# A change to a kernel

A Trainium2 kernel in Tile for eight cores. Each change is traced through the code before it is run; then its result is given, and at the end why.

## The inputs

From the reference program:

~~~python
kernel_name = 'mk_seq_postln_d1_jaxref_r8_22d9c9'
_drawn_inputs = setup_float32
def setup_float32(seed: int=0):
    np.random.seed(seed)
    _w = jnp.asarray
    def _L0_attn_setup():
        import jax, jax.numpy as jnp
        import numpy as np
        B, S, E, H, Dh = (2, 256, 128, 16, 64)
        key = jax.random.key(0)
        ks = jax.random.split(key, 8)
        w = 0.02
        return {'x': jax.random.normal(ks[0], (B, S, E), jnp.float32), 'Wq': jax.random.normal(ks[1], (H, Dh, E), jnp.float32) * w, 'bq': jax.random.normal(ks[2], (H, Dh), jnp.float32) * w, 'Wk': jax.random.normal(ks[3], (H, Dh, E), jnp.float32) * w, 'bk': jax.random.normal(ks[4], (H, Dh), jnp.float32) * w, 'Wv': jax.random.normal(ks[5], (H, Dh, E), jnp.float32) * w, 'bv': jax.random.normal(ks[6], (H, Dh), jnp.float32) * w, 'proj': jax.random.normal(ks[7], (H * Dh, E), jnp.float32) * w}
    _L0_attn_in = _L0_attn_setup()
    def _L0_ffn_setup():
        import jax, jax.numpy as jnp
        import numpy as np
        B, S, H = (2, 128, 128)
        E, I = (16, 64)
        TOP_K = 2
        N_SHARED = 2
        SCALE = 1.0
        IS = I * N_SHARED
        key = jax.random.key(0)
        ks = jax.random.split(key, 8)
        sd = 0.02
        return {'hidden_states': jax.random.normal(ks[0], (B, S, H), jnp.float32), 'gate_w': jax.random.normal(ks[1], (E, H), jnp.float32) * sd, 'w_gate': jax.random.normal(ks[2], (E, H, I), jnp.float32) * sd, 'w_up': jax.random.normal(ks[3], (E, H, I), jnp.float32) * sd, 'w_down': jax.random.normal(ks[4], (E, I, H), jnp.float32) * sd, 'ws_gate': jax.random.normal(ks[5], (H, IS), jnp.float32) * sd, 'ws_up': jax.random.normal(ks[6], (H, IS), jnp.float32) * sd, 'ws_down': jax.random.normal(ks[7], (IS, H), jnp.float32) * sd}
    _L0_ffn_in = _L0_ffn_setup()
    _d = {'L0_attn_x': _L0_attn_in['x'], 'L0_attn_Wq': _L0_attn_in['Wq'], 'L0_attn_bq': _L0_attn_in['bq'], 'L0_attn_Wk': _L0_attn_in['Wk'], 'L0_attn_bk': _L0_attn_in['bk'], 'L0_attn_Wv': _L0_attn_in['Wv'], 'L0_attn_bv': _L0_attn_in['bv'], 'L0_attn_proj': _L0_attn_in['proj'], 'L0_ffn_gate_w': _L0_ffn_in['gate_w'], 'L0_ffn_w_gate': _L0_ffn_in['w_gate'], 'L0_ffn_w_up': _L0_ffn_in['w_up'], 'L0_ffn_w_down': _L0_ffn_in['w_down'], 'L0_ffn_ws_gate': _L0_ffn_in['ws_gate'], 'L0_ffn_ws_up': _L0_ffn_in['ws_up'], 'L0_ffn_ws_down': _L0_ffn_in['ws_down']}
    _x0 = _d['L0_attn_x']
    _d['L0_attn_x'] = jax.random.normal(jax.random.fold_in(jax.random.key(0), 1), (4, 1024, 128), dtype=_x0.dtype)
    del _x0
    return _d
def setup_float32(seed=0):
    import zlib
    import numpy as np
    out = dict(_drawn_inputs(seed))
    spreads = {}
    factors = {'L0_attn_Wq': 8.0,
     'L0_attn_bq': 8.0,
     'L0_attn_Wk': 8.0,
     'L0_attn_bk': 8.0,
     'L0_attn_Wv': 8.0,
     'L0_attn_bv': 8.0,
     'L0_attn_proj': 8.0,
     'L0_ffn_gate_w': 8.0,
     'L0_ffn_w_gate': 8.0,
     'L0_ffn_w_up': 8.0,
     'L0_ffn_w_down': 8.0,
     'L0_ffn_ws_gate': 8.0,
     'L0_ffn_ws_up': 8.0,
     'L0_ffn_ws_down': 8.0}
    for name, (base, spread) in spreads.items():
        noise = np.random.default_rng([zlib.crc32(name.encode()), seed]).standard_normal(out[name].shape)
        drawn = base * np.exp(spread * noise) if base else spread * noise
        out[name] = jnp.asarray(drawn.astype(out[name].dtype))
    for name, factor in factors.items():
        out[name] = (out[name] * factor).astype(out[name].dtype)
    return out
def setup_inputs():
    return {k: jnp.asarray(v).astype(jnp.bfloat16) for k, v in setup_float32(0).items()}
~~~

## The kernel

This version passes the check below.

~~~python
import numpy as np
import concourse.bass as bass
import concourse.tile as tile
from concourse import mybir
F32 = mybir.dt.float32
BF = mybir.dt.bfloat16
ALU = mybir.AluOpType
ACTF = mybir.ActivationFunctionType
def input_shard_spec():
    return {
        "L0_attn_x": (("core_a", "core_b"), None, None),
        "L0_attn_Wq": ("hbm", None, None),
        "L0_attn_Wk": ("hbm", None, None),
        "L0_attn_Wv": ("hbm", None, None),
        "L0_attn_bq": ("hbm", None),
        "L0_attn_bv": ("hbm", None),
    }
def kernel(tc, ins, outs):
    nc = tc.nc
    out = outs[0]
    x = ins["L0_attn_x"]
    sel_np = np.zeros((128, 9, 128), np.float32)
    for c in range(8):
        sel_np[2 * c, c, 0:64] = 1.0
        sel_np[2 * c + 1, c, 64:128] = 1.0
    sel_np[16, 8, :] = 1.0
    sel_dr = nc.inline_tensor(sel_np, name="sel_c")
    with (
        tc.tile_pool(name="const", bufs=1) as cp,
        tc.tile_pool(name="work", bufs=2) as wp,
        tc.tile_pool(name="pp", bufs=6) as pp,
        tc.psum_pool(name="ps_s", bufs=2) as ps_s,
        tc.psum_pool(name="ps_o", bufs=2) as ps_o,
        tc.psum_pool(name="ps_m", bufs=2) as ps_m,
    ):
        x_sb = cp.tile([128, 8, 128], BF, name="x_sb")
        wq = cp.tile([64, 8, 128], BF, name="wq")
        wk = cp.tile([64, 8, 128], BF, name="wk")
        wv = cp.tile([128, 4, 128], BF, name="wv")
        bq = cp.tile([64, 8], BF, name="bq")
        bv = cp.tile([128, 4], BF, name="bv")
        ident_f = cp.tile([128, 128], F32, name="ident_f")
        ident = cp.tile([128, 128], BF, name="ident")
        xres = cp.tile([128, 4, 128], BF, name="xres")
        projd = cp.tile([128, 16, 128], BF, name="projd")
        gw = cp.tile([16, 128], BF, name="gw")
        wg = cp.tile([128, 9, 128], BF, name="wg")
        wu = cp.tile([128, 9, 128], BF, name="wu")
        wd = cp.tile([128, 9, 128], BF, name="wd")
        nc.gpsimd.memset(ident_f[:], 1.0)
        nc.gpsimd.affine_select(
            out=ident[:], in_=ident_f[:], pattern=[[-1, 128]], compare_op=ALU.is_equal,
            fill=0.0, base=0, channel_multiplier=1,
        )
        nc.sync.dma_start(out=x_sb[:], in_=x[0].rearrange("(k p) e -> p k e", p=128))
        nc.scalar.dma_start(out=wq[:], in_=ins["L0_attn_Wq"].rearrange("h d e -> d h e"))
        nc.scalar.dma_start(out=wk[:], in_=ins["L0_attn_Wk"].rearrange("h d e -> d h e"))
        nc.sync.dma_start(
            out=wv[:], in_=ins["L0_attn_Wv"].rearrange("(c two) d e -> (two d) c e", two=2)
        )
        nc.sync.dma_start(out=bq[:], in_=ins["L0_attn_bq"].rearrange("h d -> d h"))
        nc.sync.dma_start(
            out=bv[:], in_=ins["L0_attn_bv"].rearrange("(c two) d -> (two d) c", two=2)
        )
        pid = nc.sync.partition_id()
        hh = pid % 2
        nc.sync.dma_start(
            out=xres[:], in_=x[0][bass.ds(hh * 512, 512), :].rearrange("(k p) e -> p k e", p=128)
        )
        pr = ins["L0_attn_proj"].rearrange("(r d) e -> d r e", d=64)
        nc.sync.dma_start(out=projd[0:64], in_=pr)
        nc.sync.dma_start(out=projd[64:128], in_=pr)
        nc.sync.dma_start(out=gw[:], in_=ins["L0_ffn_gate_w"][:, :])
        for t, a, s in ((wg, "w_gate", "ws_gate"), (wu, "w_up", "ws_up")):
            nc.sync.dma_start(
                out=t[:, 0:8, :].rearrange("h c (e i) -> h (c e) i", e=2),
                in_=ins["L0_ffn_" + a].rearrange("e h i -> h e i"),
            )
            nc.sync.dma_start(out=t[:, 8, :], in_=ins["L0_ffn_" + s][:, :])
        nc.sync.dma_start(
            out=wd[:, 0:8, :],
            in_=ins["L0_ffn_w_down"].rearrange("(c two) i h -> (two i) c h", two=2),
        )
        nc.sync.dma_start(out=wd[:, 8, :], in_=ins["L0_ffn_ws_down"][:, :])
        xT = cp.tile([128, 1024], BF, name="xT")
        xt_ps = ps_m.tile([128, 1024], BF, tag="m", name="xt_ps")
        for k in range(8):
            nc.tensor.transpose(xt_ps[:, k * 128 : (k + 1) * 128], x_sb[:, k, :], ident[:])
        nc.vector.tensor_copy(xT[:, 0:512], xt_ps[:, 0:512])
        nc.scalar.copy(xT[:, 512:1024], xt_ps[:, 512:1024])
        A = cp.tile([128, 8, 128], BF, name="A")
        for half in range(2):
            a_ps = ps_m.tile([128, 4, 128], F32, tag="m", name="a_ps")
            for j in range(4):
                h = half * 4 + j
                nc.tensor.matmul(a_ps[:, j, :], wq[:, h, :], wk[:, h, :], start=True, stop=True)
            if half == 0:
                nc.vector.tensor_copy(A[:, 0:4, :], a_ps[:])
            else:
                nc.scalar.copy(A[:, 4:8, :], a_ps[:])
        gb = cp.tile([128, 8], F32, name="gb")
        gb_ps = ps_m.tile([128, 8], F32, tag="m", name="gb_ps")
        for h in range(8):
            nc.tensor.matmul(gb_ps[:, h : h + 1], wk[:, h, :], bq[:, h : h + 1], start=True, stop=True)
        nc.vector.tensor_copy(gb[:], gb_ps[:])
        wvT = cp.tile([128, 512], BF, name="wvT")
        wv_ps = ps_m.tile([128, 512], BF, tag="m", name="wv_ps")
        for c in range(4):
            nc.tensor.transpose(wv_ps[:, c * 128 : (c + 1) * 128], wv[:, c, :], ident[:])
        nc.vector.tensor_copy(wvT[:], wv_ps[:])
        gwT = cp.tile([128, 16], BF, name="gwT")
        V = cp.tile([128, 8, 8, 66], BF, name="V")
        nc.gpsimd.memset(V[:], 1.0)
        G = cp.tile([128, 8, 1024], BF, name="G")
        zT = cp.tile([128, 4, 16, 64], BF, name="zT")
        rl = cp.tile([128, 4, 8, 2], F32, name="rl")
        eps = cp.tile([128, 1], F32, name="eps")
        nc.gpsimd.memset(eps[:], -0.5)
        sel = cp.tile([128, 9, 128], BF, name="sel")
        nc.gpsimd.dma_start(out=sel[:], in_=sel_dr[:, :, :])
        ces = [cp.tile([128, 128], BF, name=f"ce{i}") for i in range(2)]
        for t in ces:
            nc.gpsimd.memset(t[:], 0.0)
            nc.gpsimd.memset(t[:, 16:17], 0.5)
        def do_G(h):
            for hf in range(2):
                g_ps = ps_m.tile([128, 512], F32, tag="m", name="g_ps")
                nc.tensor.matmul(
                    g_ps[:], A[:, h, :], xT[:, hf * 512 : (hf + 1) * 512], start=True, stop=True
                )
                nc.vector.tensor_scalar_add(
                    G[:, h, hf * 512 : (hf + 1) * 512], g_ps[:], gb[:, h : h + 1]
                )
        def do_V(kt):
            v_ps = ps_m.tile([128, 8, 64], F32, tag="m", name="v_ps")
            nc.tensor.matmul(v_ps[:], xT[:, kt * 128 : (kt + 1) * 128], wvT[:], start=True, stop=True)
            nc.vector.tensor_copy(V[:, kt, :, 0:64], v_ps[:])
        def layernorm_coef(src):
            st6 = wp.tile([128, 6], F32, name="st6")
            mv = wp.tile([128, 2], F32, name="mv")
            ve = wp.tile([128, 1], F32, name="ve")
            rstd = wp.tile([128, 1], F32, name="rstd")
            nc.vector.bn_stats(st6[:], src)
            nc.vector.bn_aggr(mv[:], st6[:])
            nc.vector.tensor_scalar_add(ve[:], mv[:, 1:2], 1e-5)
            nc.gpsimd.tensor_tensor(rstd[:], ve[:], eps[:], op=ALU.pow)
            return mv, rstd
        units = []
        blocks = [(st, kt) for st in range(8) for kt in range(st + 1)]
        for u in range(9):
            units.append(blocks[4 * u : 4 * u + 4])
        recv = [cp.tile([128, 8, 128], BF, name=f"recv{p}") for p in range(4)]
        outsb = [cp.tile([128, 128], BF, name=f"outsb{p}") for p in range(4)]
        def attention(p):
            ptiles = {}
            otile = {}
            def qk_exp(u):
                s_ps = ps_s.tile([128, 2, 512], F32, tag="s", name="s_ps")
                for j, (st, kt) in enumerate(units[u]):
                    for a in range(2):
                        nc.tensor.matmul(
                            s_ps[:, a, j * 128 : (j + 1) * 128],
                            xT[:, kt * 128 : (kt + 1) * 128],
                            G[:, 2 * p + a, st * 128 : (st + 1) * 128],
                            start=True, stop=True,
                        )
                pt = pp.tile([128, 2, 512], BF, tag="p", name="pt")
                nc.scalar.activation(pt[:], s_ps[:], ACTF.Exp, scale=0.125)
                for j, (st, kt) in enumerate(units[u]):
                    if st == kt:
                        sl = pt[:, :, j * 128 : (j + 1) * 128]
                        nc.gpsimd.affine_select(
                            out=sl, in_=sl, pattern=[[0, 2], [1, 128]], compare_op=ALU.is_ge,
                            fill=0.0, base=0, channel_multiplier=-1,
                        )
                ptiles[u] = pt
            def pv(u):
                pt = ptiles.pop(u)
                for j, (st, kt) in enumerate(units[u]):
                    if st % 2 == 0 and kt == 0:
                        otile[st // 2] = ps_o.tile([128, 2, 2, 65], F32, tag="o", name="o_ps")
                    o_ps = otile[st // 2]
                    for a in range(2):
                        nc.tensor.matmul(
                            o_ps[:, st % 2, a, :],
                            pt[:, a, j * 128 : (j + 1) * 128],
                            V[:, kt, 2 * p + a, 0:65],
                            start=(st % 2 == 0 and kt == 0 and a == 0),
                            stop=(st % 2 == 1 and kt == st and a == 1),
                            skip_group_check=True,
                        )
                    if st % 2 == 1 and kt == st:
                        finish(st // 2)
            def finish(q):
                o_ps = otile.pop(q)
                r = rl[:, p, 2 * q : 2 * q + 2, :]
                nc.vector.reciprocal(r, o_ps[:, :, :, 64])
                z = wp.tile([128, 2, 2, 64], BF, name="z")
                nc.vector.tensor_tensor(
                    z[:], o_ps[:, :, :, 0:64],
                    r.unsqueeze(3).to_broadcast([128, 2, 2, 64]), op=ALU.mult,
                )
                zt_ps = ps_m.tile([128, 256], BF, tag="m", name="zt_ps")
                for s in range(2):
                    nc.tensor.transpose(
                        zt_ps[:, s * 128 : (s + 1) * 128],
                        z[:, s, :, :].rearrange("p a d -> p (a d)"), ident[:],
                    )
                nc.vector.tensor_scalar(
                    zT[:, p, :, 16 * q : 16 * q + 16].rearrange("q r i -> q i r"),
                    zt_ps[:].rearrange("q (i r) -> q i r", r=16),
                    bv[:, p : p + 1], 0.125, op0=ALU.add, op1=ALU.mult,
                )
            qk_exp(0)
            for u in range(9):
                if u + 1 < 9:
                    qk_exp(u + 1)
                pv(u)
        def moe(p):
            hp = wp.tile([128, 128], F32, name="hp")
            for a in range(2):
                y_ps = ps_m.tile([128, 128], F32, tag="m", name="y_ps")
                sl = slice(64 * a, 64 * a + 64)
                for r in range(16):
                    nc.tensor.matmul(
                        y_ps[sl, :], zT[sl, p, r, :], projd[sl, r, :],
                        start=(r == 0), stop=(r == 15),
                    )
                nc.vector.tensor_tensor(hp[sl, :], y_ps[sl, :], xres[sl, p, :], op=ALU.add)
            mv, rstd = layernorm_coef(hp[:])
            h = wp.tile([128, 128], F32, name="h")
            hb = wp.tile([128, 128], BF, name="hb")
            nc.vector.tensor_scalar(hb[:], hp[:], mv[:, 0:1], rstd[:], op0=ALU.subtract, op1=ALU.mult)
            nc.vector.tensor_scalar(h[:], hp[:], mv[:, 0:1], rstd[:], op0=ALU.subtract, op1=ALU.mult)
            ht_ps = ps_m.tile([128, 128], BF, tag="m", name="ht_ps")
            nc.tensor.transpose(ht_ps[:], hb[:], ident[:])
            hT = wp.tile([128, 128], BF, name="hT")
            nc.vector.tensor_copy(hT[:], ht_ps[:])
            lg = ps_m.tile([128, 16], F32, tag="m", name="lg")
            nc.tensor.matmul(lg[:], hT[:], gwT[:], start=True, stop=True)
            m8 = wp.tile([128, 8], F32, name="m8")
            nc.vector.max(m8[:], lg[:])
            nm = wp.tile([128, 1], F32, name="nm")
            nc.vector.tensor_scalar_mul(nm[:], m8[:, 0:1], -1.0)
            ex = wp.tile([128, 16], F32, name="ex")
            ssum = wp.tile([128, 1], F32, name="ssum")
            nc.scalar.activation(ex[:], lg[:], ACTF.Exp, bias=nm[:], accum_out=ssum[:])
            msk = wp.tile([128, 16], F32, name="msk")
            nc.vector.scalar_tensor_tensor(
                msk[:], lg[:], m8[:, 1:2], ex[:], op0=ALU.is_ge, op1=ALU.mult
            )
            rs = wp.tile([128, 1], F32, name="rs")
            nc.vector.reciprocal(rs[:], ssum[:])
            ce = ces[p % 2]
            nc.vector.tensor_scalar(ce[:, 0:16], msk[:], rs[:], 0.5, op0=ALU.mult, op1=ALU.mult)
            ct_ps = ps_m.tile([128, 128], BF, tag="m", name="ct_ps")
            nc.tensor.transpose(ct_ps[:], ce[:], ident[:])
            cT = wp.tile([128, 128], BF, name="cT")
            nc.vector.tensor_copy(cT[:], ct_ps[:])
            m3 = wp.tile([128, 9, 128], BF, name="m3")
            for c3 in range(3):
                gp = ps_m.tile([128, 3, 128], F32, tag="m", name="gp")
                for j in range(3):
                    nc.tensor.matmul(gp[:, j, :], wg[:, 3 * c3 + j, :], hT[:], start=True, stop=True)
                up = ps_m.tile([128, 3, 128], F32, tag="m", name="up")
                for j in range(3):
                    nc.tensor.matmul(up[:, j, :], wu[:, 3 * c3 + j, :], hT[:], start=True, stop=True)
                th = wp.tile([128, 3, 128], BF, name="th")
                nc.scalar.activation(th[:], gp[:], ACTF.Tanh, scale=0.5)
                m1 = wp.tile([128, 3, 128], BF, name="m1")
                nc.vector.scalar_tensor_tensor(m1[:], th[:], 1.0, gp[:], op0=ALU.add, op1=ALU.mult)
                m2 = wp.tile([128, 3, 128], BF, name="m2")
                nc.vector.tensor_tensor(m2[:], m1[:], up[:], op=ALU.mult)
                cb = ps_m.tile([128, 3, 128], F32, tag="m", name="cb")
                for j in range(3):
                    c = 3 * c3 + j
                    nc.tensor.matmul(cb[:, j, :], sel[:, c, :], cT[:], start=True, stop=True)
                nc.vector.tensor_tensor(m3[:, 3 * c3 : 3 * c3 + 3, :], m2[:], cb[:], op=ALU.mult)
            f_ps = ps_m.tile([128, 128], F32, tag="m", name="f_ps")
            for c in range(9):
                nc.tensor.matmul(f_ps[:], m3[:, c, :], wd[:, c, :], start=(c == 0), stop=(c == 8))
            o2 = wp.tile([128, 128], F32, name="o2")
            nc.vector.tensor_tensor(o2[:], f_ps[:], h[:], op=ALU.add)
            mv2, rstd2 = layernorm_coef(o2[:])
            nc.vector.tensor_scalar(
                outsb[p][:], o2[:], mv2[:, 0:1], rstd2[:], op0=ALU.subtract, op1=ALU.mult
            )
        do_G(0)
        do_G(1)
        for kt in range(8):
            do_V(kt)
        gw_ps = ps_m.tile([128, 16], BF, tag="m", name="gw_ps")
        nc.tensor.transpose(gw_ps[:], gw[:], ident[0:16, 0:16])
        nc.vector.tensor_copy(gwT[:], gw_ps[:])
        def send(p):
            with tc.collective(
                replica_groups=[list(range(8))], shared_outs=[recv[p][:]], sems=1
            ) as cc:
                (rs_,) = cc.sems
                inc = cc.remote_dma_broadcast_einops(
                    recv[p][:], outsb[p][:], remote_sem=rs_, repeat="R p f -> S p R f"
                )
                cc.wait_inc(rs_, inc, acquire=[recv[p][:]])
            nc.sync.dma_start(
                out=out.rearrange("b s e -> (b s) e").rearrange("(r t q) e -> t q r e", r=8, t=4)[p],
                in_=recv[p][:],
            )
        for p in range(4):
            attention(p)
            if p + 1 < 4:
                do_G(2 * p + 2)
                do_G(2 * p + 3)
            moe(p)
            send(p)
~~~

## The check

Each version is built for the chip and then run in the instruction-level simulator with its race detector on. The run must end, and the outputs must be finite and agree with the reference within bounds. A version can fail by a data race, a semaphore race, a deadlock, NaN or inf, wrong values, a read of memory that it has not written, or a refusal by the build. The simulator fills memory that was never written with NaN and refuses most reads of bytes that still belong to an earlier tile. Tile gives a tile its slot at its first write; tiles of one tag take their slots in the order in which the code first writes them, while other ready work may be reordered; a deadlock over slots is found when the kernel is built.

## Change 1, to the kernel above

~~~diff
--- before.py
+++ after.py
@@ -21,17 +21,18 @@
     x = ins["L0_attn_x"]
     sel_np = np.zeros((128, 9, 128), np.float32)
     for c in range(8):
-        sel_np[2 * c, c, 0:64] = 1.0
-        sel_np[2 * c + 1, c, 64:128] = 1.0
+        sel_np[c, c, 0:64] = 1.0
+        sel_np[8 + c, c, 64:128] = 1.0
     sel_np[16, 8, :] = 1.0
     sel_dr = nc.inline_tensor(sel_np, name="sel_c")
     with (
         tc.tile_pool(name="const", bufs=1) as cp,
         tc.tile_pool(name="work", bufs=2) as wp,
         tc.tile_pool(name="pp", bufs=6) as pp,
-        tc.psum_pool(name="ps_s", bufs=2) as ps_s,
+        tc.psum_pool(name="ps_s", bufs=3) as ps_s,
         tc.psum_pool(name="ps_o", bufs=2) as ps_o,
-        tc.psum_pool(name="ps_m", bufs=2) as ps_m,
+        tc.psum_pool(name="ps_m", bufs=3) as ps_m,
+        tc.manual_schedule(engines={mybir.EngineType.PE, mybir.EngineType.Activation}),
     ):
         x_sb = cp.tile([128, 8, 128], BF, name="x_sb")
         wq = cp.tile([64, 8, 128], BF, name="wq")
@@ -47,18 +48,33 @@
         wg = cp.tile([128, 9, 128], BF, name="wg")
         wu = cp.tile([128, 9, 128], BF, name="wu")
         wd = cp.tile([128, 9, 128], BF, name="wd")
+        sel = cp.tile([128, 9, 128], BF, name="sel")
+        V = cp.tile([128, 8, 8, 66], BF, name="V")
+        gwT = cp.tile([128, 16], BF, name="gwT")
+        G = cp.tile([128, 8, 1024], BF, name="G")
+        zT = cp.tile([128, 4, 16, 64], BF, name="zT")
+        rl = cp.tile([128, 4, 8, 2], F32, name="rl")
+        mhalf = cp.tile([128, 1], F32, name="mhalf")
+        ces = [cp.tile([128, 128], BF, name=f"ce{i}") for i in range(2)]
+        xv = x[0].rearrange("(k p) e -> p k e", p=128)
+        nc.sync.dma_start(out=x_sb[:, 0:4], in_=xv[:, 0:4])
+        nc.scalar.dma_start(out=wq[:], in_=ins["L0_attn_Wq"].rearrange("h d e -> d h e"))
+        nc.scalar.dma_start(out=wk[:], in_=ins["L0_attn_Wk"].rearrange("h d e -> d h e"))
+        nc.sync.dma_start(
+            out=wv[:], in_=ins["L0_attn_Wv"].rearrange("(c two) d e -> (two d) c e", two=2)
+        )
+        nc.sync.dma_start(out=x_sb[:, 4:8], in_=xv[:, 4:8])
+        nc.sync.dma_start(out=bq[:], in_=ins["L0_attn_bq"].rearrange("h d -> d h"))
         nc.gpsimd.memset(ident_f[:], 1.0)
         nc.gpsimd.affine_select(
             out=ident[:], in_=ident_f[:], pattern=[[-1, 128]], compare_op=ALU.is_equal,
             fill=0.0, base=0, channel_multiplier=1,
         )
-        nc.sync.dma_start(out=x_sb[:], in_=x[0].rearrange("(k p) e -> p k e", p=128))
-        nc.scalar.dma_start(out=wq[:], in_=ins["L0_attn_Wq"].rearrange("h d e -> d h e"))
-        nc.scalar.dma_start(out=wk[:], in_=ins["L0_attn_Wk"].rearrange("h d e -> d h e"))
-        nc.sync.dma_start(
-            out=wv[:], in_=ins["L0_attn_Wv"].rearrange("(c two) d e -> (two d) c e", two=2)
-        )
-        nc.sync.dma_start(out=bq[:], in_=ins["L0_attn_bq"].rearrange("h d -> d h"))
+        nc.gpsimd.memset(V[:, :, :, 64:65], 1.0)
+        nc.gpsimd.memset(mhalf[:], -0.5)
+        for t in ces:
+            nc.gpsimd.memset(t[:], 0.0)
+            nc.gpsimd.memset(t[:, 16:17], 0.5)
         nc.sync.dma_start(
             out=bv[:], in_=ins["L0_attn_bv"].rearrange("(c two) d -> (two d) c", two=2)
         )
@@ -70,7 +86,9 @@
         pr = ins["L0_attn_proj"].rearrange("(r d) e -> d r e", d=64)
         nc.sync.dma_start(out=projd[0:64], in_=pr)
         nc.sync.dma_start(out=projd[64:128], in_=pr)
-        nc.sync.dma_start(out=gw[:], in_=ins["L0_ffn_gate_w"][:, :])
+        gwv = ins["L0_ffn_gate_w"].rearrange("(c two) h -> two c h", two=2)
+        for e2 in range(2):
+            nc.sync.dma_start(out=gw[8 * e2 : 8 * e2 + 8, :], in_=gwv[e2])
         for t, a, s in ((wg, "w_gate", "ws_gate"), (wu, "w_up", "ws_up")):
             nc.sync.dma_start(
                 out=t[:, 0:8, :].rearrange("h c (e i) -> h (c e) i", e=2),
@@ -82,59 +100,121 @@
             in_=ins["L0_ffn_w_down"].rearrange("(c two) i h -> (two i) c h", two=2),
         )
         nc.sync.dma_start(out=wd[:, 8, :], in_=ins["L0_ffn_ws_down"][:, :])
+        nc.gpsimd.dma_start(out=sel[:], in_=sel_dr[:, :, :])
         xT = cp.tile([128, 1024], BF, name="xT")
-        xt_ps = ps_m.tile([128, 1024], BF, tag="m", name="xt_ps")
-        for k in range(8):
-            nc.tensor.transpose(xt_ps[:, k * 128 : (k + 1) * 128], x_sb[:, k, :], ident[:])
-        nc.vector.tensor_copy(xT[:, 0:512], xt_ps[:, 0:512])
-        nc.scalar.copy(xT[:, 512:1024], xt_ps[:, 512:1024])
         A = cp.tile([128, 8, 128], BF, name="A")
-        for half in range(2):
+        gb = cp.tile([128, 8], F32, name="gb")
+        wvT = cp.tile([128, 512], BF, name="wvT")
+        def do_xT(half):
+            xt_ps = ps_m.tile([128, 512], BF, tag="m", name="xt_ps")
+            for k in range(4):
+                nc.tensor.transpose(
+                    xt_ps[:, k * 128 : (k + 1) * 128], x_sb[:, 4 * half + k, :], ident[:]
+                )
+            nc.vector.tensor_copy(xT[:, half * 512 : half * 512 + 512], xt_ps[:])
+        def do_A(half):
             a_ps = ps_m.tile([128, 4, 128], F32, tag="m", name="a_ps")
             for j in range(4):
                 h = half * 4 + j
                 nc.tensor.matmul(a_ps[:, j, :], wq[:, h, :], wk[:, h, :], start=True, stop=True)
-            if half == 0:
-                nc.vector.tensor_copy(A[:, 0:4, :], a_ps[:])
-            else:
-                nc.scalar.copy(A[:, 4:8, :], a_ps[:])
-        gb = cp.tile([128, 8], F32, name="gb")
-        gb_ps = ps_m.tile([128, 8], F32, tag="m", name="gb_ps")
-        for h in range(8):
-            nc.tensor.matmul(gb_ps[:, h : h + 1], wk[:, h, :], bq[:, h : h + 1], start=True, stop=True)
-        nc.vector.tensor_copy(gb[:], gb_ps[:])
-        wvT = cp.tile([128, 512], BF, name="wvT")
-        wv_ps = ps_m.tile([128, 512], BF, tag="m", name="wv_ps")
-        for c in range(4):
-            nc.tensor.transpose(wv_ps[:, c * 128 : (c + 1) * 128], wv[:, c, :], ident[:])
-        nc.vector.tensor_copy(wvT[:], wv_ps[:])
-        gwT = cp.tile([128, 16], BF, name="gwT")
-        V = cp.tile([128, 8, 8, 66], BF, name="V")
-        nc.gpsimd.memset(V[:], 1.0)
-        G = cp.tile([128, 8, 1024], BF, name="G")
-        zT = cp.tile([128, 4, 16, 64], BF, name="zT")
-        rl = cp.tile([128, 4, 8, 2], F32, name="rl")
-        eps = cp.tile([128, 1], F32, name="eps")
-        nc.gpsimd.memset(eps[:], -0.5)
-        sel = cp.tile([128, 9, 128], BF, name="sel")
-        nc.gpsimd.dma_start(out=sel[:], in_=sel_dr[:, :, :])
-        ces = [cp.tile([128, 128], BF, name=f"ce{i}") for i in range(2)]
-        for t in ces:
-            nc.gpsimd.memset(t[:], 0.0)
-            nc.gpsimd.memset(t[:, 16:17], 0.5)
-        def do_G(h):
-            for hf in range(2):
-                g_ps = ps_m.tile([128, 512], F32, tag="m", name="g_ps")
+            nc.scalar.copy(A[:, 4 * half : 4 * half + 4, :], a_ps[:])
+        def do_gb():
+            gb_ps = ps_m.tile([128, 8], F32, tag="m", name="gb_ps")
+            for h in range(8):
                 nc.tensor.matmul(
-                    g_ps[:], A[:, h, :], xT[:, hf * 512 : (hf + 1) * 512], start=True, stop=True
-                )
-                nc.vector.tensor_scalar_add(
-                    G[:, h, hf * 512 : (hf + 1) * 512], g_ps[:], gb[:, h : h + 1]
-                )
+                    gb_ps[:, h : h + 1], wk[:, h, :], bq[:, h : h + 1], start=True, stop=True
+                )
+            nc.vector.tensor_copy(gb[:], gb_ps[:])
+        def do_wvT():
+            wv_ps = ps_m.tile([128, 512], BF, tag="m", name="wv_ps")
+            for c in range(4):
+                nc.tensor.transpose(wv_ps[:, c * 128 : (c + 1) * 128], wv[:, c, :], ident[:])
+            nc.vector.tensor_copy(wvT[:], wv_ps[:])
+        def do_gwT():
+            gw_ps = ps_m.tile([128, 16], BF, tag="m", name="gw_ps")
+            nc.tensor.transpose(gw_ps[:], gw[:], ident[0:16, 0:16])
+            nc.vector.tensor_copy(gwT[:], gw_ps[:])
+        def do_G(h, hf):
+            g_ps = ps_m.tile([128, 512], F32, tag="m", name="g_ps")
+            nc.tensor.matmul(
+                g_ps[:], A[:, h, :], xT[:, hf * 512 : (hf + 1) * 512], start=True, stop=True
+            )
+            nc.vector.tensor_scalar_add(
+                G[:, h, hf * 512 : (hf + 1) * 512], g_ps[:], gb[:, h : h + 1]
+            )
         def do_V(kt):
             v_ps = ps_m.tile([128, 8, 64], F32, tag="m", name="v_ps")
             nc.tensor.matmul(v_ps[:], xT[:, kt * 128 : (kt + 1) * 128], wvT[:], start=True, stop=True)
             nc.vector.tensor_copy(V[:, kt, :, 0:64], v_ps[:])
+        blocks = [(st, kt) for st in range(8) for kt in range(st + 1)]
+        units = [
+            (p, a, blocks[4 * g : 4 * g + 4]) for p in range(4) for g in range(9) for a in range(2)
+        ]
+        pts = {}
+        otile = {}
+        pending = []
+        def qk(i):
+            p, a, bl = units[i]
+            s_ps = ps_s.tile([128, 512], F32, tag="s", name="s_ps")
+            for j, (st, kt) in enumerate(bl):
+                nc.tensor.matmul(
+                    s_ps[:, j * 128 : (j + 1) * 128],
+                    xT[:, kt * 128 : (kt + 1) * 128],
+                    G[:, 2 * p + a, st * 128 : (st + 1) * 128],
+                    start=True, stop=True,
+                )
+            pt = pp.tile([128, 512], BF, tag="p", name="pt")
+            nc.scalar.activation(pt[:], s_ps[:], ACTF.Exp, scale=0.125)
+            for j, (st, kt) in enumerate(bl):
+                if st == kt:
+                    sl = pt[:, j * 128 : (j + 1) * 128]
+                    nc.gpsimd.affine_select(
+                        out=sl, in_=sl, pattern=[[1, 128]], compare_op=ALU.is_ge,
+                        fill=0.0, base=0, channel_multiplier=-1,
+                    )
+            pts[i] = pt
+        def pv(i):
+            p, a, bl = units[i]
+            pt = pts.pop(i)
+            for j, (st, kt) in enumerate(bl):
+                q = st // 2
+                if a == 0 and st % 2 == 0 and kt == 0:
+                    otile[p, q] = ps_o.tile([128, 2, 2, 65], F32, tag="o", name="o_ps")
+                o_ps = otile[p, q]
+                nc.tensor.matmul(
+                    o_ps[:, st % 2, a, :],
+                    pt[:, j * 128 : (j + 1) * 128],
+                    V[:, kt, 2 * p + a, 0:65],
+                    start=(st % 2 == 0 and kt == 0 and a == 0),
+                    stop=(st % 2 == 1 and kt == st and a == 1),
+                    skip_group_check=True,
+                )
+                if a == 1 and st % 2 == 1 and kt == st:
+                    finish(p, q)
+        def finish(p, q):
+            o_ps = otile.pop((p, q))
+            r = rl[:, p, 2 * q : 2 * q + 2, :]
+            nc.vector.reciprocal(r, o_ps[:, :, :, 64])
+            z = wp.tile([128, 2, 2, 64], BF, name="z")
+            nc.vector.tensor_tensor(
+                z[:], o_ps[:, :, :, 0:64],
+                r.unsqueeze(3).to_broadcast([128, 2, 2, 64]), op=ALU.mult,
+            )
+            def tr():
+                zt_ps = ps_m.tile([128, 256], BF, tag="m", name="zt_ps")
+                for s in range(2):
+                    nc.tensor.transpose(
+                        zt_ps[:, s * 128 : (s + 1) * 128],
+                        z[:, s, :, :].rearrange("p a d -> p (a d)"), ident[:],
+                    )
+                nc.vector.tensor_scalar(
+                    zT[:, p, :, 16 * q : 16 * q + 16].rearrange("q r i -> q i r"),
+                    zt_ps[:].rearrange("q (i r) -> q i r", r=16),
+                    bv[:, p : p + 1], 0.125, op0=ALU.add, op1=ALU.mult,
+                )
+            pending.append(tr)
+        recv = [cp.tile([128, 8, 128], BF, name=f"recv{p}") for p in range(4)]
+        outsb = [cp.tile([128, 128], BF, name=f"outsb{p}") for p in range(4)]
         def layernorm_coef(src):
             st6 = wp.tile([128, 6], F32, name="st6")
             mv = wp.tile([128, 2], F32, name="mv")
@@ -143,82 +223,15 @@
             nc.vector.bn_stats(st6[:], src)
             nc.vector.bn_aggr(mv[:], st6[:])
             nc.vector.tensor_scalar_add(ve[:], mv[:, 1:2], 1e-5)
-            nc.gpsimd.tensor_tensor(rstd[:], ve[:], eps[:], op=ALU.pow)
+            nc.gpsimd.tensor_tensor(rstd[:], ve[:], mhalf[:], op=ALU.pow)
             return mv, rstd
-        units = []
-        blocks = [(st, kt) for st in range(8) for kt in range(st + 1)]
-        for u in range(9):
-            units.append(blocks[4 * u : 4 * u + 4])
-        recv = [cp.tile([128, 8, 128], BF, name=f"recv{p}") for p in range(4)]
-        outsb = [cp.tile([128, 128], BF, name=f"outsb{p}") for p in range(4)]
-        def attention(p):
-            ptiles = {}
-            otile = {}
-            def qk_exp(u):
-                s_ps = ps_s.tile([128, 2, 512], F32, tag="s", name="s_ps")
-                for j, (st, kt) in enumerate(units[u]):
-                    for a in range(2):
-                        nc.tensor.matmul(
-                            s_ps[:, a, j * 128 : (j + 1) * 128],
-                            xT[:, kt * 128 : (kt + 1) * 128],
-                            G[:, 2 * p + a, st * 128 : (st + 1) * 128],
-                            start=True, stop=True,
-                        )
-                pt = pp.tile([128, 2, 512], BF, tag="p", name="pt")
-                nc.scalar.activation(pt[:], s_ps[:], ACTF.Exp, scale=0.125)
-                for j, (st, kt) in enumerate(units[u]):
-                    if st == kt:
-                        sl = pt[:, :, j * 128 : (j + 1) * 128]
-                        nc.gpsimd.affine_select(
-                            out=sl, in_=sl, pattern=[[0, 2], [1, 128]], compare_op=ALU.is_ge,
-                            fill=0.0, base=0, channel_multiplier=-1,
-                        )
-                ptiles[u] = pt
-            def pv(u):
-                pt = ptiles.pop(u)
-                for j, (st, kt) in enumerate(units[u]):
-                    if st % 2 == 0 and kt == 0:
-                        otile[st // 2] = ps_o.tile([128, 2, 2, 65], F32, tag="o", name="o_ps")
-                    o_ps = otile[st // 2]
-                    for a in range(2):
-                        nc.tensor.matmul(
-                            o_ps[:, st % 2, a, :],
-                            pt[:, a, j * 128 : (j + 1) * 128],
-                            V[:, kt, 2 * p + a, 0:65],
-                            start=(st % 2 == 0 and kt == 0 and a == 0),
-                            stop=(st % 2 == 1 and kt == st and a == 1),
-                            skip_group_check=True,
-                        )
-                    if st % 2 == 1 and kt == st:
-                        finish(st // 2)
-            def finish(q):
-                o_ps = otile.pop(q)
-                r = rl[:, p, 2 * q : 2 * q + 2, :]
-                nc.vector.reciprocal(r, o_ps[:, :, :, 64])
-                z = wp.tile([128, 2, 2, 64], BF, name="z")
-                nc.vector.tensor_tensor(
-                    z[:], o_ps[:, :, :, 0:64],
-                    r.unsqueeze(3).to_broadcast([128, 2, 2, 64]), op=ALU.mult,
-                )
-                zt_ps = ps_m.tile([128, 256], BF, tag="m", name="zt_ps")
-                for s in range(2):
-                    nc.tensor.transpose(
-                        zt_ps[:, s * 128 : (s + 1) * 128],
-                        z[:, s, :, :].rearrange("p a d -> p (a d)"), ident[:],
-                    )
-                nc.vector.tensor_scalar(
-                    zT[:, p, :, 16 * q : 16 * q + 16].rearrange("q r i -> q i r"),
-                    zt_ps[:].rearrange("q (i r) -> q i r", r=16),
-                    bv[:, p : p + 1], 0.125, op0=ALU.add, op1=ALU.mult,
-                )
-            qk_exp(0)
-            for u in range(9):
-                if u + 1 < 9:
-                    qk_exp(u + 1)
-                pv(u)
-        def moe(p):
-            hp = wp.tile([128, 128], F32, name="hp")
-            for a in range(2):
+        class Moe:
+            def __init__(self, p, tail):
+                self.p, self.tail = p, tail
+                self.hp = wp.tile([128, 128], F32, name="hp")
+                self.m3 = wp.tile([128, 9, 128], BF, name="m3")
+            def y(self, a):
+                p = self.p
                 y_ps = ps_m.tile([128, 128], F32, tag="m", name="y_ps")
                 sl = slice(64 * a, 64 * a + 64)
                 for r in range(16):
@@ -226,72 +239,109 @@
                         y_ps[sl, :], zT[sl, p, r, :], projd[sl, r, :],
                         start=(r == 0), stop=(r == 15),
                     )
-                nc.vector.tensor_tensor(hp[sl, :], y_ps[sl, :], xres[sl, p, :], op=ALU.add)
-            mv, rstd = layernorm_coef(hp[:])
-            h = wp.tile([128, 128], F32, name="h")
-            hb = wp.tile([128, 128], BF, name="hb")
-            nc.vector.tensor_scalar(hb[:], hp[:], mv[:, 0:1], rstd[:], op0=ALU.subtract, op1=ALU.mult)
-            nc.vector.tensor_scalar(h[:], hp[:], mv[:, 0:1], rstd[:], op0=ALU.subtract, op1=ALU.mult)
-            ht_ps = ps_m.tile([128, 128], BF, tag="m", name="ht_ps")
-            nc.tensor.transpose(ht_ps[:], hb[:], ident[:])
-            hT = wp.tile([128, 128], BF, name="hT")
-            nc.vector.tensor_copy(hT[:], ht_ps[:])
-            lg = ps_m.tile([128, 16], F32, tag="m", name="lg")
-            nc.tensor.matmul(lg[:], hT[:], gwT[:], start=True, stop=True)
-            m8 = wp.tile([128, 8], F32, name="m8")
-            nc.vector.max(m8[:], lg[:])
-            nm = wp.tile([128, 1], F32, name="nm")
-            nc.vector.tensor_scalar_mul(nm[:], m8[:, 0:1], -1.0)
-            ex = wp.tile([128, 16], F32, name="ex")
-            ssum = wp.tile([128, 1], F32, name="ssum")
-            nc.scalar.activation(ex[:], lg[:], ACTF.Exp, bias=nm[:], accum_out=ssum[:])
-            msk = wp.tile([128, 16], F32, name="msk")
-            nc.vector.scalar_tensor_tensor(
-                msk[:], lg[:], m8[:, 1:2], ex[:], op0=ALU.is_ge, op1=ALU.mult
-            )
-            rs = wp.tile([128, 1], F32, name="rs")
-            nc.vector.reciprocal(rs[:], ssum[:])
-            ce = ces[p % 2]
-            nc.vector.tensor_scalar(ce[:, 0:16], msk[:], rs[:], 0.5, op0=ALU.mult, op1=ALU.mult)
-            ct_ps = ps_m.tile([128, 128], BF, tag="m", name="ct_ps")
-            nc.tensor.transpose(ct_ps[:], ce[:], ident[:])
-            cT = wp.tile([128, 128], BF, name="cT")
-            nc.vector.tensor_copy(cT[:], ct_ps[:])
-            m3 = wp.tile([128, 9, 128], BF, name="m3")
-            for c3 in range(3):
-                gp = ps_m.tile([128, 3, 128], F32, tag="m", name="gp")
-                for j in range(3):
-                    nc.tensor.matmul(gp[:, j, :], wg[:, 3 * c3 + j, :], hT[:], start=True, stop=True)
-                up = ps_m.tile([128, 3, 128], F32, tag="m", name="up")
-                for j in range(3):
-                    nc.tensor.matmul(up[:, j, :], wu[:, 3 * c3 + j, :], hT[:], start=True, stop=True)
-                th = wp.tile([128, 3, 128], BF, name="th")
-                nc.scalar.activation(th[:], gp[:], ACTF.Tanh, scale=0.5)
-                m1 = wp.tile([128, 3, 128], BF, name="m1")
-                nc.vector.scalar_tensor_tensor(m1[:], th[:], 1.0, gp[:], op0=ALU.add, op1=ALU.mult)
-                m2 = wp.tile([128, 3, 128], BF, name="m2")
+                nc.vector.tensor_tensor(self.hp[sl, :], y_ps[sl, :], xres[sl, p, :], op=ALU.add)
+                if a == 1:
+                    mv, rstd = layernorm_coef(self.hp[:])
+                    self.hb = wp.tile([128, 128], BF, name="hb")
+                    nc.vector.tensor_scalar(
+                        self.hb[:], self.hp[:], mv[:, 0:1], rstd[:], op0=ALU.subtract, op1=ALU.mult
+                    )
+                    self.h = wp.tile([128, 128], F32, name="h")
+                    nc.gpsimd.tensor_scalar(
+                        self.h[:], self.hp[:], mv[:, 0:1], rstd[:], op0=ALU.subtract, op1=ALU.mult
+                    )
+            def ht(self):
+                ht_ps = ps_m.tile([128, 128], BF, tag="m", name="ht_ps")
+                nc.tensor.transpose(ht_ps[:], self.hb[:], ident[:])
+                self.hT = wp.tile([128, 128], BF, name="hT")
+                nc.vector.tensor_copy(self.hT[:], ht_ps[:])
+            def lg(self):
+                lg = ps_m.tile([128, 16], F32, tag="m", name="lg")
+                nc.tensor.matmul(lg[:], self.hT[:], gwT[:], start=True, stop=True)
+                m8 = wp.tile([128, 8], F32, name="m8")
+                nc.vector.max(m8[:], lg[:])
+                nm = wp.tile([128, 1], F32, name="nm")
+                nc.vector.tensor_scalar_mul(nm[:], m8[:, 0:1], -1.0)
+                ex = wp.tile([128, 16], F32, name="ex")
+                ssum = wp.tile([128, 1], F32, name="ssum")
+                nc.scalar.activation(ex[:], lg[:], ACTF.Exp, bias=nm[:], accum_out=ssum[:])
+                msk = wp.tile([128, 16], F32, name="msk")
+                nc.vector.scalar_tensor_tensor(
+                    msk[:], lg[:], m8[:, 1:2], ex[:], op0=ALU.is_ge, op1=ALU.mult
+                )
+                rs = wp.tile([128, 1], F32, name="rs")
+                nc.vector.reciprocal(rs[:], ssum[:])
+                self.ce = ces[self.p % 2]
+                nc.vector.tensor_scalar(
+                    self.ce[:, 0:16], msk[:], rs[:], 0.5, op0=ALU.mult, op1=ALU.mult
+                )
+            def ct(self):
+                ct_ps = ps_m.tile([128, 128], BF, tag="m", name="ct_ps")
+                nc.tensor.transpose(ct_ps[:], self.ce[:], ident[:])
+                self.cT = wp.tile([128, 128], BF, name="cT")
+                nc.vector.tensor_copy(self.cT[:], ct_ps[:])
+                if not self.tail:
+                    self.cb = wp.tile([128, 8, 128], BF, name="cb_sb")
+                    for e2 in range(2):
+                        nc.sync.dma_start(
+                            out=self.cb[64 * e2 : 64 * e2 + 64],
+                            in_=self.cT[8 * e2 : 8 * e2 + 8, :].unsqueeze(0).to_broadcast([64, 8, 128]),
+                        )
+            def g(self, c4):
+                self.gp = ps_m.tile([128, 4, 128], F32, tag="m", name="gp")
+                for j in range(4):
+                    nc.tensor.matmul(self.gp[:, j, :], wg[:, 4 * c4 + j, :], self.hT[:], start=True, stop=True)
+                self.th = wp.tile([128, 4, 128], F32, name="th")
+                nc.scalar.activation(self.th[:], self.gp[:], ACTF.Tanh, scale=0.5)
+            def u(self, c4):
+                up = ps_m.tile([128, 4, 128], F32, tag="m", name="up")
+                for j in range(4):
+                    nc.tensor.matmul(up[:, j, :], wu[:, 4 * c4 + j, :], self.hT[:], start=True, stop=True)
+                m1 = wp.tile([128, 4, 128], BF, name="m1")
+                nc.vector.scalar_tensor_tensor(
+                    m1[:], self.th[:], 1.0, self.gp[:], op0=ALU.add, op1=ALU.mult
+                )
+                m2 = wp.tile([128, 4, 128], BF, name="m2")
                 nc.vector.tensor_tensor(m2[:], m1[:], up[:], op=ALU.mult)
-                cb = ps_m.tile([128, 3, 128], F32, tag="m", name="cb")
-                for j in range(3):
-                    c = 3 * c3 + j
-                    nc.tensor.matmul(cb[:, j, :], sel[:, c, :], cT[:], start=True, stop=True)
-                nc.vector.tensor_tensor(m3[:, 3 * c3 : 3 * c3 + 3, :], m2[:], cb[:], op=ALU.mult)
-            f_ps = ps_m.tile([128, 128], F32, tag="m", name="f_ps")
-            for c in range(9):
-                nc.tensor.matmul(f_ps[:], m3[:, c, :], wd[:, c, :], start=(c == 0), stop=(c == 8))
-            o2 = wp.tile([128, 128], F32, name="o2")
-            nc.vector.tensor_tensor(o2[:], f_ps[:], h[:], op=ALU.add)
-            mv2, rstd2 = layernorm_coef(o2[:])
-            nc.vector.tensor_scalar(
-                outsb[p][:], o2[:], mv2[:, 0:1], rstd2[:], op0=ALU.subtract, op1=ALU.mult
-            )
-        do_G(0)
-        do_G(1)
-        for kt in range(8):
-            do_V(kt)
-        gw_ps = ps_m.tile([128, 16], BF, tag="m", name="gw_ps")
-        nc.tensor.transpose(gw_ps[:], gw[:], ident[0:16, 0:16])
-        nc.vector.tensor_copy(gwT[:], gw_ps[:])
+                if not self.tail:
+                    self.m2s = getattr(self, "m2s", []) + [m2]
+                    nc.gpsimd.tensor_tensor(
+                        self.m3[:, 4 * c4 : 4 * c4 + 4, :], m2[:], self.cb[:, 4 * c4 : 4 * c4 + 4, :],
+                        op=ALU.mult,
+                    )
+                else:
+                    cb = ps_m.tile([128, 4, 128], F32, tag="m", name="cb")
+                    for j in range(4):
+                        nc.tensor.matmul(
+                            cb[:, j, :], sel[:, 4 * c4 + j, :], self.cT[:], start=True, stop=True
+                        )
+                    nc.vector.tensor_tensor(
+                        self.m3[:, 4 * c4 : 4 * c4 + 4, :], m2[:], cb[:], op=ALU.mult
+                    )
+            def gu8(self):
+                gp = ps_m.tile([128, 2, 128], F32, tag="m", name="gu8")
+                nc.tensor.matmul(gp[:, 0, :], wg[:, 8, :], self.hT[:], start=True, stop=True)
+                nc.tensor.matmul(gp[:, 1, :], wu[:, 8, :], self.hT[:], start=True, stop=True)
+                th = wp.tile([128, 128], F32, name="th8")
+                nc.scalar.activation(th[:], gp[:, 0, :], ACTF.Tanh, scale=0.5)
+                m1 = wp.tile([128, 128], BF, name="m18")
+                nc.vector.scalar_tensor_tensor(m1[:], th[:], 1.0, gp[:, 0, :], op0=ALU.add, op1=ALU.mult)
+                nc.vector.scalar_tensor_tensor(
+                    self.m3[:, 8, :], m1[:], 0.5, gp[:, 1, :], op0=ALU.mult, op1=ALU.mult
+                )
+            def f(self):
+                p = self.p
+                f_ps = ps_m.tile([128, 128], F32, tag="m", name="f_ps")
+                order = [8] + list(range(8))
+                for n, c in enumerate(order):
+                    nc.tensor.matmul(f_ps[:], self.m3[:, c, :], wd[:, c, :], start=(n == 0), stop=(n == 8))
+                o2 = wp.tile([128, 128], F32, name="o2")
+                nc.vector.tensor_tensor(o2[:], f_ps[:], self.h[:], op=ALU.add)
+                mv2, rstd2 = layernorm_coef(o2[:])
+                nc.vector.tensor_scalar(
+                    outsb[p][:], o2[:], mv2[:, 0:1], rstd2[:], op0=ALU.subtract, op1=ALU.mult
+                )
+                send(p)
         def send(p):
             with tc.collective(
                 replica_groups=[list(range(8))], shared_outs=[recv[p][:]], sems=1
@@ -305,10 +355,61 @@
                 out=out.rearrange("b s e -> (b s) e").rearrange("(r t q) e -> t q r e", r=8, t=4)[p],
                 in_=recv[p][:],
             )
-        for p in range(4):
-            attention(p)
-            if p + 1 < 4:
-                do_G(2 * p + 2)
-                do_G(2 * p + 3)
-            moe(p)
-            send(p)
+        do_xT(0)
+        do_A(0)
+        do_gb()
+        do_G(0, 0)
+        do_G(1, 0)
+        do_wvT()
+        do_xT(1)
+        slots = {}
+        def at(p, k, fn, *args):
+            slots.setdefault(18 * p + k, []).append((fn, args))
+        for kt, k in ((2, 0), (3, 2), (4, 4), (5, 6), (6, 9), (7, 11)):
+            at(0, k, do_V, kt)
+        at(0, 1, do_G, 0, 1)
+        at(0, 3, do_G, 1, 1)
+        at(0, 5, do_A, 1)
+        at(0, 8, do_G, 2, 0)
+        at(0, 10, do_G, 2, 1)
+        at(0, 12, do_G, 3, 0)
+        at(0, 13, do_G, 3, 1)
+        at(0, 15, do_gwT)
+        moes = {}
+        def mo(p, name, *args):
+            if p not in moes:
+                moes[p] = Moe(p, True)
+            getattr(moes[p], name)(*args)
+        STAGES = [
+            (1, "y", 0), (2, "y", 1), (5, "ht"), (6, "lg"), (7, "g", 0), (9, "ct"), (10, "u", 0),
+            (11, "g", 1), (12, "u", 1), (13, "gu8"), (17, "f"),
+        ]
+        for p in range(1, 4):
+            for k, name, *args in STAGES:
+                at(p, k, mo, p - 1, name, *args)
+            if p < 3:
+                at(p, 3, do_G, 2 * p + 2, 0)
+                at(p, 4, do_G, 2 * p + 2, 1)
+                at(p, 14, do_G, 2 * p + 3, 0)
+                at(p, 15, do_G, 2 * p + 3, 1)
+        N = len(units)
+        qk(0)
+        do_V(0)
+        qk(1)
+        do_V(1)
+        for i in range(N):
+            if i + 2 < N:
+                qk(i + 2)
+            pend, pending[:] = pending[:], []
+            for fn in pend:
+                fn()
+            for fn, args in slots.get(i, []):
+                fn(*args)
+            pv(i)
+        for fn in pending:
+            fn()
+        for name, *args in [
+            ("y", 0), ("y", 1), ("ht",), ("lg",), ("g", 0), ("gu8",), ("ct",), ("u", 0), ("g", 1),
+            ("u", 1), ("f",),
+        ]:
+            mo(3, name, *args)
~~~

### Trace

1. The diff, in order.
 - `sel_np`: row pairing (2c, 2c+1) becomes (c, 8+c).
 - Pools: `ps_s` 2 to 3, `ps_m` 2 to 3, and a `manual_schedule` for PE and Activation.
 - Const tiles are declared earlier, `eps` becomes `mhalf`, and the `V` memset shrinks to column 64.
 - `x_sb` is loaded in two halves; `gw` in two row groups of 8.
 - Prologue work becomes functions (`do_xT`, `do_A`, `do_gb`, `do_wvT`, `do_gwT`); `do_G(h, hf)` now makes one half.
 - Attention units become (p, g, a): 72 units with `s_ps` [128,512] and `pt` [128,512]; transposes of `z` are deferred through `pending`.
 - `moe` becomes class `Moe`, with chunks of 4, 4 and 1.
 - A driver loop uses `slots` to interleave all of it.

2. PSUM space. `s_ps` is 512 fp32 = 2 KiB, one bank, times 3. `o_ps` is 260 fp32, one bank, times 2. The largest `m` tile is 512 fp32, one bank, times 3. The sum is 8 banks, and the Trainium skill's PSUM page gives 8 per partition. It fits exactly.

3. Expert order. Is the permutation consistent? `gwv[e2]` gives rows c holding expert 2c+e2, so logit column 8·e2+c is expert 2c+e2. `sel[c, c, 0:64]` picks expert 2c for the lower half and row 8+c picks 2c+1 for the upper half. The weight chunk c holds `(e i)` with e=0 in 0:64. These agree. Chunk 8 no longer uses `sel` row 16; the factor 0.5 is the immediate in `gu8`.

4. `V`. Column 65 is no longer written, but `pv` reads `0:65` only, so columns 0..63 from `do_V` and 64 from the memset cover it. Timing of `do_V`: the block list is (0,0),(1,0),(1,1),(2,0) | (2,1),(2,2),(3,0),(3,1) | (3,2),(3,3),(4,0),(4,1) | (4,2),(4,3),(4,4),(5,0) | (5,1)..(5,4) | (5,5),(6,0),(6,1),(6,2) | (6,3)..(6,6) | (7,0)..(7,3) | (7,4)..(7,7). First use of kt=2 is `pv(2)`, made in slot 0; kt=3 is `pv(4)`, slot 2; kt=4 is `pv(6)`, slot 4; kt=5 is `pv(10)`, slot 6; kt=6 is `pv(12)`, slot 9; kt=7 is `pv(16)`, slot 11. Each write precedes its read, as slots run before `pv(i)`.

5. `G`. Does each half exist before `qk` reads it? The prologue makes `do_G(0, 0)` and `do_G(1, 0)`: `G[:, 0, 0:512]` and `G[:, 1, 0:512]`. The second halves come from `at(0, 1, do_G, 0, 1)` and `at(0, 3, do_G, 1, 1)`. The loop body begins with `if i + 2 < N: qk(i + 2)`, and only afterwards runs `slots.get(i, [])`.
 - i=0: `qk(2)` is g=1, a=0, st 2 and 3, columns 256..511. These are written.
 - i=1: `qk(3)` is g=1, a=1, the same columns of head 1. Written. Then slot 1 writes `G[:, 0, 512:1024]`.
 - i=2: `qk(4)` is g=2, a=0, with blocks (4,0) and (4,1), reading `G[:, 0, 512:640]`. Written at i=1.
 - i=3: `qk(5)` is g=2, a=1, reading `G[:, 1, 512:640]` for (4,0) and (4,1). The only write of those columns is slot 3 of the same trip, which comes after `qk(5)`.

6. Could anything else fill `G[:, 1, 512:640]` earlier? `G` is a `bufs=1` const tile with no memset. `do_G` is its only writer, and no call with h=1, hf=1 precedes slot 3. Could scheduling place the slot 3 write first? The read is recorded first, so the later `tensor_scalar_add` is an overwrite that must follow the read. The matmuls and `g_ps` are also on PE, held in code order by `manual_schedule`. So on every schedule two matmuls of unit 5 take bytes never written.

7. Consequence. The bytes hold the simulator's fill, NaN. `s_ps[:, 256:512]` of unit 5 becomes NaN, `Exp` keeps it, and `pv(5)` would carry it into head 1's `o_ps` at st=4. The diagonal select touches only st==kt, which here is (3,3), so it masks nothing of (4,0) or (4,1).

8. The other `G` calls. Heads 2 and 3 are made in slots 8, 10, 12 and 13; `qk(18)` comes at i=16. Heads 4 and 5 are made at 21, 22, 32 and 33; `qk(36)` comes at i=34. Heads 6 and 7 are made at 39, 40, 50 and 51; `qk(54)` comes at i=52. `do_A(1)` at slot 5 serves heads 4 to 7. All of these are in time, leaving one bad pair of reads.

9. `o_ps` accumulation with a=0 and a=1 in separate units. `start` is set once per tile, at (even st, kt=0, a=0). It clears the bank's bits, so the a=1 and odd-st column ranges first overwrite and then add, matching the PSUM page's account of `first_mm`. Live tiles: in g=2, a=0 opens q=2 while q=1 awaits a=1; that makes two, and `bufs=2` holds. Unit g=5 does the same with q=2 and q=3.

10. Deadlock over `m`: `gp` from slot 7 is held to `u` at slot 10, with `ct_ps` and then `up` between. The `m1` that frees `gp` needs only `th` and `gp`, not `up`, and VectorE is outside the manual schedule, so it can go ahead of `up`. The tail order g, `gu8`, `ct`, u closes the same way.

11. `Moe` operands. `tail` is always True, so the `cb` DMA path never runs. `m1`, `m2` and `m3` each take one PSUM input. GpSimd's `h` reads `hp`, `mv` and `rstd`, all SBUF. `y` at slot 1 of p follows the `zt` transposes flushed at slot 0. No fault there.

12. Weighing. The read of `G[:, 1, 512:640]` in `qk(5)` before `do_G(1, 1)` is certain on every schedule and comes early, ahead of any output. The NaN it brings follows from the read. No build refusal was found, and the checks of slots and banks closed. The forecast is a read of never-written memory, with NaN spreading as the next symptom.

Verdict before the run: it reads memory that it has not written, or goes out of bounds (chance of passing: 4 in 100).

### Result

The version read memory that it had not written, or went out of bounds.

~~~text
concourse.bass_interp.WorkerFailure: Worker process crashed during simulation: 1 (exit code 1), 2 (exit code 1), 3 (exit code 1), 4 (exit code 1), 5 (exit code 1), 6 (exit code 1), 7 (exit code 1), 8 (exit code 1)
Worker 1 raised RuntimeError: Attempt to read data for sbuf tensor G_131 (id: 23) accessed memory that's uninitialized
(The other workers' errors are in this exception's `raised`, and on stderr.)
~~~

## Trying a fix

Step 5 found this fault: `G_131` in the message is `G`, and the bytes are `G[:, 1, 512:640]`, read by `qk(5)` at i=3 ahead of slot 3. A repair must run `do_G(1, 1)` by slot 2, the latest slot that serves.

~~~diff
--- before.py
+++ after.py
@@ -369,5 +369,5 @@
             at(0, k, do_V, kt)
         at(0, 1, do_G, 0, 1)
-        at(0, 3, do_G, 1, 1)
+        at(0, 2, do_G, 1, 1)
         at(0, 5, do_A, 1)
         at(0, 8, do_G, 2, 0)
~~~

Slot 2 now writes `G[:, 1, 512:1024]`, and `qk(5)` reads it one trip later. `A`, `gb` and both halves of `xT` exist by then. In slot 2 `do_V(3)` and the moved call take two `m` tiles in turn, each freed by its own VectorE read, so three buffers suffice. The other uses of `G` and `V` recount as in time. The remaining risk is a fault later in the run that the early stop hid. Chance of passing: 88 in 100.

The patched version passed the check.

The check passed, which confirms the late write as the cause and bears out the forecast on `m` tiles; the patched version was not run on a chip. The patch cures the fault: the write now precedes its reader. It keeps the whole change: one `do_G` moves from slot 3 to slot 2, and slot 3 is left empty. Slot 1, or the prologue after `do_xT(1)`, would also serve. The limit of slot 2 holds for a loop that keeps `qk(i + 2)` ahead of the slots of the same trip.

## Why change 1 failed

The case turns on the order in which the code issues the two: a read issued before its only writer gets no dependency on it, so the write must be issued first. Before the change, `do_G(0)` and `do_G(1)` made both halves ahead of `attention(0)`. A chip would be harmed: scores of head 1 would come from whatever SBUF held (not run).

The trace in hindsight. Step 5 decided it, and step 6 closed the escape by showing a single writer. Both hold.

Step 4's slots recount correctly, and so do step 8's units 18, 36 and 54 at trips 16, 34 and 52. Step 9's "Unit g=5 does the same with q=2 and q=3" holds too, since g=5 contains (5,5) and (6,0).

The patched version, differing by one slot number, settles for the simulator the doubt left on the a=0/a=1 accumulation of step 9. Step 7's spread of NaN was not seen: the run stopped at the read.

To carry over. When producers are moved from a prologue into numbered slots of a software pipeline, compute for each produced slice the trip that first reads it, counting the lookahead (`qk(i + 2)` ahead of slot i), and check that its slot comes before that read in the code. Where the read stands ahead of the slots in the trip, as `qk(i + 2)` does, the slot must be of an earlier trip; where it stands after them, as `pv(i)` does, a slot of the same trip still serves.
